# A change to a kernel

A Trainium2 kernel in raw Bass. Each change is traced through the code before it is run; then its result is given, and at the end why.

## The inputs

From the reference program:

~~~python
kernel_name = 'mk_conv_attn_hybrid_d2_conv_nhwc96_667c4a'
~~~

The reference program's inputs, by name, type and shape:

~~~text
x: float32 [8, 64, 64, 96]
L0_conv_in_proj_w: float32 [384, 96]
L0_conv_conv_w: float32 [192, 1, 3, 3]
L0_conv_conv_b: float32 [192]
L0_conv_x_proj_weight: float32 [4, 38, 192]
L0_conv_dt_projs_weight: float32 [4, 192, 6]
L0_conv_dt_projs_bias: float32 [4, 192]
L0_conv_A_logs: float32 [768, 16]
L0_conv_Ds: float32 [768]
L0_conv_ln_w: float32 [192]
L0_conv_ln_b: float32 [192]
L0_conv_out_proj_w: float32 [96, 192]
L1_attn_Wqkv: float32 [96, 288]
L1_attn_bqkv: float32 [288]
L1_attn_Wff: float32 [96, 96]
L1_attn_bff: float32 [96]
L1_ffn_W1: float32 [384, 96]
L1_ffn_b1: float32 [384]
L1_ffn_W2: float32 [96, 384]
L1_ffn_b2: float32 [96]
~~~

## The kernel

This version passes the check below. Parts that the changes do not touch are left out, as marked.

~~~python
from contextlib import ExitStack
import concourse.bass as bass
import numpy as np
from concourse import mybir
F32 = mybir.dt.float32
F16 = mybir.dt.float16
BF16 = mybir.dt.bfloat16
F8 = mybir.dt.float8e5
ALU = mybir.AluOpType
ACT = mybir.ActivationFunctionType
AX_X = mybir.AxisListType.X
P = 128
B, H, W, D = 8, 64, 64, 96
L = H * W
DI, NS, RANK, K = 192, 16, 6, 4
DLO, DHI = 128, DI - 128
T = 512
NCH = L // T
NJ, CW = 4, P // 4
NG = DI // CW
NPR = NS // NJ // 2
NSTEP = NPR * NG
NCOL = 2 * NSTEP
HALF, TB = T // 2, 64
NB = HALF // TB
RUN = NS // NPR
# ... lines 27 to 32 left out
ROWS = T // W
TT = L // P
QT = T // P
# ... lines 36 to 44 left out
def build(nc, io, out, nb=B):
    ctx = ExitStack()
    with ctx:
# ... lines 48 to 51 left out
        ident = sb("ident", [P, P])
# ... lines 53 to 60 left out
        dsum = sb("dsum", [P, 2])
        dsk = sb("dsk", [P, 2, K])
        cb = sb("cb", [P, 2])
        gather = sb("gather", [P, CW])
# ... lines 65 to 79 left out
        u_hi = sb("u_hi", [P, L])
        y_d = sb("y_d", [P, L])
        y_hi = sb("y_hi", [P, L])
        y_a = u_lo[:, 0, :]
# ... lines 84 to 86 left out
        ps = ctx.enter_context(nc.psum_tensor("ps", [P, 8, T], F32))
        def bank(i):
            return ps[:, i, :]
# ... lines 90 to 104 left out
        pre_filled, delta_done, du_done, bc_copied = sem("pre_filled"), sem("delta_done"), sem("du_done"), sem("bc_copied")
        b_turned, bt_saved, c_written, b_written = sem("b_turned"), sem("bt_saved"), sem("c_written"), sem("b_written")
        du_turned, dut_saved = sem("du_turned"), sem("dut_saved")
        delta_loaded = [sem("delta_loaded%d" % i) for i in range(NG // 2)]
        b_loaded, c_loaded = ([sem(n + "_loaded%d" % i) for i in range(NPR)] for n in "bc")
        zeroed = sem("zeroed")
        decay_ready, drive_ready, scan_done = sem("decay_ready"), sem("drive_ready"), sem("scan_done")
        state_saved, weighted, summed, y_saved = sem("state_saved"), sem("weighted"), sem("summed"), sem("y_saved")
# ... lines 113 to 118 left out
        e_tp, e_tc, e_at, e_x2 = (sem("e_" + n) for n in ("tp", "tc", "at", "x2"))
# ... lines 120 to 123 left out
        def wait_apart(eng, s, value):
            eng.wait_ge(s, value)
            eng.sem_inc(passed, 1)
# ... lines 127 to 129 left out
        cv = Carve()
# ... lines 131 to 143 left out
        w_o = cvw(2 * D).rearrange("p (z d) -> p z d", d=D)
        lnw, lnb = cvw(2), cvw(2)
        DUPW = ROWS * 2 * W + 72
        dup_b = [[y_d[:, 0:DUPW], y_d[:, DUPW:2 * DUPW]], [y_d[:, 2 * DUPW:3 * DUPW], y_hi[:, 0:DUPW]]]
        cv = Carve()
        delta_rep = cv(NG * T).rearrange("p (g t) -> p g t", t=T)
        c_rep = [cv(2 * T) for _ in range(NPR)]
        b_diag = [cv(NB * PITCH).rearrange("p (k w) -> p k w", w=PITCH) for _ in range(NPR)]
# ... lines 152 to 158 stand in the diff
        f_dram = [nc.dram_tensor("b_runs%d" % par, (2 * FLEN,), F32, kind="Internal").ap() for par in range(2)]
        c_dram = [nc.dram_tensor("c_rows%d" % par, (NS, T), F32, kind="Internal").ap() for par in range(2)]
        cv = Carve()
        cv(TT * D)
        x1 = cv(TT * D).rearrange("p (t d) -> p t d", d=D)
        dup_d, dup_a, dup_h = ([cv(DUPW) for _ in range(2)] for _ in range(3))
        y_sh = [cv(T, DHI) for _ in range(2)]
        yv = [[cv(T), cv(T, DHI)] for _ in range(2)]
        sqv = [[cv(T), cv(T, DHI)] for _ in range(2)]
        zv = [[cv(T), cv(T, DHI)] for _ in range(2)]
# ... lines 169 to 172 left out
        cv = Carve()
# ... lines 174 to 193 left out
        assert cv.at <= XT_AT
        x_dram = io["x"].rearrange("b (t p) d -> b p t d", p=P)
        out_dram = out.rearrange("b (c q p) d -> b p c q d", p=P, q=QT)
        def rotated(tile, rows, pitch, start):
            return tile[rows, bass.ds(start, ROWS * pitch)].rearrange("p (r s) -> p r s", s=pitch)[:, :, 0:W]
        def doubled(ap):
            return ap[:, 0:ROWS * 2 * W].rearrange("p (r w) -> p r w", w=2 * W)
        def wide(v, tokens):
            return v[:, tokens].unsqueeze(2).to_broadcast([P, tokens.stop - tokens.start, D])
        def seq_rows(ap, r0):
            return ap.rearrange("p (w h) -> p h w", h=H)[:, bass.ds(r0, ROWS), :]
        NPIECE, UNITS, THIRDS = 4, 3 * (NCH // 2), 3
        SMALL, G_AT, T1_AT, KV_AT, N1_AT, M_AT = 3, 0, D + 1, 2 * D + 1, 3 * D + 1, 4 * D + 1
# ... lines 207 to 215 stand in the diff
            return slice(h * HALF + k * TB, h * HALF + (k + 1) * TB)
        class Chunk:
            def __init__(self, b, kk, c, first=False):
                self.b, self.kk, self.c, self.first = b, kk, c, first
                self.k = K_ORDER[kk]
                self.rev, self.dir = self.k >= 2, self.k % 2
                self.r0 = DHI * self.dir
                self.d0 = DHI - self.r0
                self.t0 = ((NCH - 1 - c) if self.rev else c) * T
                self.par = None
                self.early = isinstance(c, int) and kk == 0 and c < 2
            def n(self, per, local):
                return self.b * (K * NCH * per) + (self.kk * NCH + self.c) * per + local
            def saved(self, local):
                return self.b * (K * (NCH - 1) * NSTEP) + self.kk * (NCH - 1) * NSTEP + local
        def chunks(eng, b, body, pre):
            def at(kk, c, par, first=False):
                ch = Chunk(b, kk, c, first)
                ch.par = par
                return ch
            order = [at(kk, c, c % 2, kk == 0 and c == 0) for kk in range(K) for c in range(NCH)] + [None, None]
            pre(order[0], order[1])
            for ch, nx, then in zip(order, order[1:], order[2:]):
                body(ch, nx, then, 0 if ch.c == 0 else 1 if ch.c + 1 < NCH else 2)
        @block.sync
        def _(sp):
            loads = [(ident, "ident"), (gmat, "gmat"),
                     (gather, "gather"), (hmask, "hmask"),
# ... lines 244 to 252 left out
            for dst, name in loads:
                sp.dma_start(dst if isinstance(dst, bass.AP) else dst[:, :], io[name]).then_inc(w_loaded, 16)
            for par in range(2):
                sp.sem_inc(stored[par], 16)
            sp.wait_ge(w_prep, 4)
            for par in range(2):
                for h in range(2):
                    sp.dma_start(f_dram[par][h * FLEN:(h + 1) * FLEN].rearrange("(p f) -> p f", p=P), zeros).then_inc(zeroed, 16)
            sp.wait_ge(zeroed, 16 * 2 * 2)
            sp.drain().then_inc(phase_done, 1)
            sp.wait_ge(phase_done, ENGINES)
            def load_part(b, c):
                sp.dma_start(xtok[:, c * QT:(c + 1) * QT, :], x_dram[bass.ds(b, 1), :, c * QT:(c + 1) * QT, :].rearrange("o p t d -> p (o t) d"))\
                    .then_inc(x_loaded, 16)
            def load_x(sp, b):
                for c in range(NCH):
                    load_part(b, c)
            def image(b, f):
                def prepare(ch):
                    par = ch.par
                    wait_apart(sp, bc_copied, ch.n(1, 1))
                    if not ch.early:
                        for pr in range(NPR):
                            wait_apart(sp, c_loaded[pr], ch.n(16 * NJ, -16 * NJ))
                            wait_apart(sp, b_loaded[pr], ch.n(16, -16))
                    sp.dma_start(c_dram[par], bc_raw[ch.d0 + NS:ch.d0 + 2 * NS, :]).then_inc(c_written, 16)
# ... lines 279 to 285 stand in the diff
                        wait_apart(sp, b_written, ch.n(16 * 2, 16 * 2))
                        rows = f_dram[par].rearrange("(p w) -> p w", w=TROW)[:, pr * NB * PITCH:(pr + 1) * NB * PITCH]
                        sp.dma_start(b_diag[pr].rearrange("p k w -> p (k w)"), rows).then_inc(b_loaded[pr], 16)
                    def load_c(pr):
                        if not ch.first:
                            wait_apart(sp, weighted, ch.n(NSTEP, (pr + 1) * NG - NSTEP))
                        wait_apart(sp, c_written, ch.n(16, 16))
                        rows = c_dram[par][pr * RUN:(pr + 1) * RUN, :].rearrange("(j a) t -> j (a t)", a=2)
                        for j in range(NJ):
                            sp.dma_start(c_rep[pr][j * CW:(j + 1) * CW, :], rows[j:j + 1, :].to_broadcast([CW, 2 * T])).then_inc(c_loaded[pr], 16)
                    def load_delta(i):
                        if not ch.first:
                            wait_apart(sp, decay_ready, ch.n(NCOL, 2 * max(s + 1 for s in range(NG, NSTEP) if GROUPS[s] // 2 == i) - NCOL))
                        wait_apart(sp, delta_done, ch.n(2, 2))
                        r0 = 2 * CW * i
                        for g in range(2):
                            for j in range(NJ):
                                sp.dma_start(delta_rep[j * CW:(j + 1) * CW, 2 * i + g, :], t_l[1][r0 + g * CW:r0 + (g + 1) * CW, :]).then_inc(delta_loaded[i], 16)
# ... lines 304 to 309 left out
                chunks(sp, b, lambda ch, nx, then, kind: prepare(nx) if nx else None, lambda ch, nx: prepare(ch))
                rendezvous(sp, b, 1)
                load_x(sp, b)
                wait_apart(sp, x_loaded, (b * 2 + 2) * (16 * NCH))
                if f is not None:
                    for c in range(NCH):
                        wait_apart(sp, d_x1, b * NCH + c + 1)
                        load_part(f, c)
                rendezvous(sp, b, 2)
                for m in range(NCH // 2):
                    for par in range(2):
                        sp.wait_ge(f_fin, b * NCH + m * 2 + (par + 1))
                        sp.dma_start(out_dram[bass.ds(b, 1), :, bass.ds(m * 2 + par, 1), :, :].rearrange("o p c q d -> p (o c q) d"), fin[par])\
                            .then_inc(stored[par], 16)
                for par in range(2):
                    wait_apart(sp, stored[par], b * (8 * NCH) + (8 * NCH + 16))
# ... lines 326 to 333 left out
        def _(pool):
# ... lines 335 to 339 left out
            for t in range(9):
                pool.tensor_tensor(wconv[:, t, 0:DLO], w_in[:, 0:DLO], w_cw[:, t, 0:DLO], ALU.mult).then_inc(w_prep, 1)
                for z in range(2):
                    pool.tensor_tensor(wconv[:, t, DLO + z * DHI:DLO + (z + 1) * DHI], w_in[:, DLO:DI], w_cw[:, t, DLO:DI],
                                       ALU.mult).then_inc(w_prep, 1)
# ... lines 345 to 352 left out
            def image(b, f):
                def times_u(ch, v):
                    pool.wait_ge(delta_done, ch.n(2, v + 1))
                    if not (ch.first and v == 0):
                        pool.wait_ge(du_turned, ch.n(2, v))
                    cols = bass.ds(ch.t0, T)
                    in_time = lambda ap: ap.rearrange("p (h k t) -> p h k t", h=2, k=NB)
                    pool.tensor_tensor(du.rearrange("p (k h t) -> p h k t", h=2, k=NB), in_time(t_l[v]),
                                       in_time(u_lo[:, ch.dir, cols] if v else u_hi[:, cols]), ALU.mult).then_inc(du_done, 1)
                def pre(ch, nx):
                    for v in range(2):
                        times_u(ch, v)
                def body(ch, nx, then, kind):
                    for s in range(NSTEP):
                        pool.wait_ge(scan_done, ch.n(NSCAN, 2 * s + 2))
                        if kind != 2:
                            pool.wait_ge(state_saved, ch.saved(ch.c * NSTEP + (s + 1)))
                        if s % NG == 0:
                            pool.wait_ge(c_loaded[s // NG], ch.n(16 * NJ, 16 * NJ))
                        h = hst[s].rearrange("p a t -> p (a t)")
                        pool.tensor_tensor(h, h, c_rep[s // NG], ALU.mult).then_inc(weighted, 1)
                        if nx:
                            if s == 4:
                                times_u(nx, 0)
                            if s == 6:
                                times_u(nx, 1)
                chunks(pool, b, body, pre)
                rendezvous(pool, b, 1)
                def double_hi(r):
                    n, p = b * NCH + r, r % 2
                    wait_apart(pool, d_y, n * 2 + 2)
                    if r >= 2:
                        wait_apart(pool, d_shift, n - 1)
                    for h in range(2):
                        pool.tensor_copy(doubled(dup_h[p])[:, :, h * W:(h + 1) * W], seq_rows(y_hi[:, :], r * ROWS)).then_inc(d_duph, 1)
                def gate(r):
# ... lines 389 to 391 left out
                    for z in range(2):
                        pool.tensor_tensor(yv[p][z], yv[p][z], zv[p][z], ALU.mult).then_inc(d_g, 1)
                def inverse_deviation(r):
                    n, tokens = b * NCH + r, slice(r * QT, (r + 1) * QT)
# ... lines 396 to 410 left out
                def scale_rest(ln):
# ... lines 412 to 414 left out
                    pool.tensor_tensor(xa[:, remaining, 0:D], cen[:, remaining, :], wide(sm[3], remaining), ALU.mult).then_inc(e_xa_rest, 1)
# ... lines 416 to 432 left out
        def _(act):
# ... lines 434 to 436 left out
            act.activation(negA[:], negA[:], ACT.Copy, scale=-1.0).then_inc(w_act, 1)
            act.activation(wz[:, :], w_in[:, DI:2 * DI], ACT.Copy).then_inc(w_act, 1)
# ... lines 439 to 441 left out
            def copy_turned(f):
                for c in range(NCH):
                    act.wait_ge(xpose, f * NCH + c + 1)
                    act.activation(xT_img[:, ROWS * c + 1:ROWS * (c + 1) + 1, 1:W + 1],
                                   bank(c % 2)[0:D, :].rearrange("p (r w) -> p r w", w=W), ACT.Copy).then_inc(xt_copied, 1)
# ... lines 447 to 458 left out
            def silu_hi(f, r2, par):
# ... lines 460 to 462 left out
                half = slice(par * DHI, (par + 1) * DHI)
                src = bank(1)[half, :].rearrange("p (r w) -> p r w", w=W)
                for to in (slice(0, DHI), slice(DHI, P)):
                    for h in range(2):
                        act.activation(doubled(dup_b[par][1][to, :])[:, :, h * W:(h + 1) * W], src, ACT.Silu, bias=cb[half, 1:2])\
                            .then_inc(conv_silu, 1)
            def image(b, f):
                def softplus(ch, v):
                    act.wait_ge(pre_filled, ch.n(2, v + 1))
                    if not ch.first:
                        act.wait_ge(du_done, ch.n(2, v - 1))
                        for i in ((0, 1) if v else (2,)):
                            act.wait_ge(delta_loaded[i], ch.n(32 * NJ, 0))
                    act.activation(t_l[v], bank(HI_BANK + v), ACT.Softplus, bias=dtb[:, 1 - v, ch.k:ch.k + 1]).then_inc(delta_done, 1)
                def copy_bc(ch):
                    act.wait_ge(pre_filled, ch.n(2, 1))
                    if not ch.first:
                        act.wait_ge(c_written, ch.n(16, 0))
                        act.wait_ge(b_turned, ch.n(1, 0))
                    r = slice(ch.d0, ch.d0 + 2 * NS)
                    act.activation(bc_raw[r, :], bank(HI_BANK)[r, :], ACT.Copy).then_inc(bc_copied, 1)
                def save_bt(ch):
# ... lines 485 to 491 stand in the diff
                        act.wait_ge(drive_ready, ch.n(NSTEP, -NSTEP))
                    w, d = ((DHI, slice(DLO, DI)), (DLO, slice(0, DLO)))[v]
                    act.activation(du_t[ch.par][:, :, d], bank(HI_BANK + v)[:, 0:NB * w].rearrange("p (k d) -> p k d", d=w), ACT.Copy).then_inc(dut_saved, 1)
                def load_delta(ch, g):
                    if not ch.first:
                        wait_apart(act, decay_ready, ch.n(NCOL, 2 * (NG + 2) - NCOL))
                    wait_apart(act, delta_done, ch.n(2, 1))
                    r = slice(ch.r0 + (g - 4) * CW, ch.r0 + (g - 3) * CW)
                    for j in range(NJ):
                        act.dma_start(delta_rep[j * CW:(j + 1) * CW, g, :], t_l[0][r, :]).then_inc(delta_loaded[2], 16)
                def pre(ch, nx):
                    copy_bc(ch)
                    softplus(ch, 0)
                    softplus(ch, 1)
# ... lines 506 to 508 left out
                    save_du(ch, 0)
                    save_du(ch, 1)
                    for s in range(AHEAD):
                        decays(ch, s)
                def save_state(ch, s):
                    act.wait_ge(scan_done, ch.n(NSCAN, 2 * s + 2))
                    col = 0 if ch.rev else T - 1
                    act.activation(state[:, 2 * s:2 * s + 2], hst[s][:, :, col], ACT.Copy).then_inc(state_saved, 1)
# ... lines 517 to 523 stand in the diff
                        i = g * NJ + 2 * pr + a
                        act.activation(hst[s][:, a, :], delta_rep[:, g, :], ACT.Exp,
                                       scale=negA[:, ch.k, i:i + 1]).then_inc(decay_ready, 1)
                def body(ch, nx, then, kind):
                    for s in range(NSTEP):
                        if s == 0:
                            if kind != 0:
                                before = Chunk(ch.b, ch.kk, ch.c - 1)
                                before.par = 1 - ch.par
                                save_state(before, NSTEP - 1)
                        elif kind != 2:
                            save_state(ch, s - 1)
                        if nx:
                            if s == 2:
                                copy_bc(nx)
                            if s == 9:
                                save_du(nx, 0)
                            if s == 10:
                                save_du(nx, 1)
                        if s + AHEAD < NSTEP:
                            decays(ch, s + AHEAD)
                        elif nx:
                            decays(nx, s + AHEAD - NSTEP)
                        if nx and s == 4:
                            save_bt(nx)
                            softplus(nx, 0)
                            softplus(nx, 1)
                            load_delta(nx, 4)
                        if nx and s == 5:
                            load_delta(nx, 5)
                chunks(act, b, body, pre)
                rendezvous(act, b, 1)
                def double(r, half):
                    n, p = b * NCH + r, r % 2
                    act.wait_ge(d_y, n * 2 + 1)
                    dst, src = ((dup_d[p], y_d[:, :]), (dup_a[p], y_a))[half]
                    for h in range(2):
                        act.activation(doubled(dst)[:, :, h * W:(h + 1) * W], seq_rows(src, r * ROWS), ACT.Copy).then_inc(d_dup, 1)
                def shift(r):
# ... lines 563 to 565 left out
                    act.activation(y_sh[p].rearrange("p (r w) -> p r w", w=W),
                                   rotated(dup_h[p], slice(DHI, P), 2 * W + 1, r * ROWS), ACT.Copy).then_inc(d_shift, 1)
# ... lines 568 to 571 left out
                def gates(r):
                    n, p = b * NCH + r, r % 2
                    for z in range(2):
                        act.wait_ge(d_z, n * 2 + z + 1)
                        act.activation(zv[p][z], bank(4 * p + 1 + z)[0:(P, DHI)[z], :], ACT.Silu).then_inc(d_sz, 1)
# ... lines 577 to 581 left out
                def save_bypass(r):
                    n, p = b * NCH + r, r % 2
                    act.wait_ge(d_pb, n + 1)
                    act.activation(o_b[p], bank(4 * p + 1)[0:D, :], ACT.Copy).then_inc(d_ob, 1)
                def save_out(r):
                    n, p = b * NCH + r, r % 2
                    act.wait_ge(d_pw, n + 1)
                    act.activation(o_w[p], bank(4 * p + 3)[0:D + 1, :], ACT.Copy).then_inc(d_ow, 1)
# ... lines 590 to 621 left out
                def save_gram():
                    act.wait_ge(e_sm, b * 5 + 1)
                    act.activation(g_sb, small(D + 1, G_AT, D + 1), ACT.Copy).then_inc(e_smc, 1)
                def save_keyed():
                    act.wait_ge(e_sm, b * 5 + 2)
                    act.activation(t1_sb, small(D + 1, T1_AT, D), ACT.Copy).then_inc(e_smc, 1)
                def save_folded():
                    act.wait_ge(e_sm, b * 5 + 4)
                    act.activation(n1_sb, small(D, N1_AT, D), ACT.Copy).then_inc(e_smc, 1)
                def save_turned(m):
                    for p in range(2):
                        act.wait_ge(e_tp, b * NCH + m * 2 + (p + 1))
                        act.activation(xaT[p], bank(5 + p)[0:D + 1, :], ACT.Copy).then_inc(e_tc, 1)
                def quantize(c2):
                    for p in range(2):
                        wait_apart(act, f_tp, b * NCH + c2 * 2 + p + 1)
                        act.activation(qx[p], bank(3 + p)[0:D, :], ACT.Copy, saturate=False).then_inc(f_qx, 1)
                def save_up(c2, p):
                    for m in range(FM):
                        act.wait_ge(f_h, (b * NCH + c2 * 2 + p) * FM + m + 1)
                        act.activation(y16[p][m], bank(5 + m), ACT.Copy).then_inc(f_y16, 1)
# ... lines 643 to 721 left out
        def _(pe):
            pe.wait_ge(w_loaded, 16 * N_LOADS)
            for k in range(K):
                r0 = DHI * (k % 2)
# ... lines 726 to 728 left out
                pe.matmul(bank(2 * (k % 2) + 1)[r0:r0 + DHI, 0:DI], w_dx[:, k, DLO:DI], w_dt[:, k, :], start=True, stop=True).then_inc(w_fold, 1)
# ... lines 730 to 732 left out
            def turn_image(f):
                pe.wait_ge(x_loaded, (f * 2 + 1) * (16 * NCH))
                for c in range(NCH):
                    if c >= 2:
                        pe.wait_ge(xt_copied, f * (NCH + NPIECE) + c - 1)
                    for q in range(QT):
                        mm = pe.transpose(bank(c % 2)[0:D, q * P:(q + 1) * P], xtok[:, c * QT + q, :], ident[:, :])
                    mm.then_inc(xpose, 1)
# ... lines 741 to 743 left out
            def convolve(f, unit, third):
                r2, kind = unit // 3, unit % 3
                n = f * (NCH // 2) + r2
                def tap(to, t, par, channels):
                    dy, dx = t // 3, t % 3
                    r0 = (r2 * 2 + par) * ROWS + dy
                    return pe.matmul(to.rearrange("p (r w) -> p r w", w=W), wconv[:, t, channels],
                                     xT_img[:, r0:r0 + ROWS, dx:dx + W],
# ... lines 752 to 757 left out
                for t in range(3 * third, 3 * third + 3):
                    if kind < 2:
                        mm = tap(bank(2 * kind), t, kind, slice(0, P))
                    else:
                        for par in range(2):
                            mm = tap(bank(1)[par * DHI:(par + 1) * DHI, :], t, par, slice(P, P + DHI))
                if third == 2:
                    mm.then_inc(conv_done, 1)
            def image(b, f):
                def project_lo(ch, v):
                    z = 1 - v
                    if not ch.first:
                        pe.wait_ge(dut_saved, ch.n(2, v - 1))
                    pe.matmul(bank(HI_BANK + v), xw_lo[:, ch.k, z * P:(z + 1) * P], u_lo[:, ch.dir, bass.ds(ch.t0, T)], start=True, stop=False)
                def project_hi(ch, v):
                    z = 1 - v
                    pe.matmul(bank(HI_BANK + v), xw_hi[:, ch.k, z * P:(z + 1) * P], u_hi[:, bass.ds(ch.t0, T)], start=False, stop=True).then_inc(pre_filled, 1)
                def turn_b(ch):
                    wait_apart(pe, bc_copied, ch.n(1, 1))
# ... lines 777 to 786 stand in the diff
                    r = slice(0, P) if v else slice(ch.r0, ch.r0 + DHI)
                    w = r.stop - r.start
                    for k in range(NB):
                        mm = pe.transpose(bank(HI_BANK + v)[:, k * w:(k + 1) * w], du[r, k * P:(k + 1) * P], ident[r, r])
                    mm.then_inc(du_turned, 1)
                def fill(ch, s):
                    pr, g = s // NG, GROUPS[s]
                    if s in (0, 2):
                        wait_apart(pe, dut_saved, ch.n(2, 1 + s // 2))
                    if s % NG == 0:
                        wait_apart(pe, b_loaded[pr], ch.n(16, 16))
                    if not (ch.first and s < 2):
                        wait_apart(pe, scan_done, ch.n(NSCAN, 2 * (s - 2) + 2))
                    for k in range(NB):
                        spots = b_diag[pr][:, k, :].rearrange("p (t j a) -> p j t a", j=NJ, a=2)
                        for j in range(NJ):
                            for h in range(2):
                                rows = slice(h * TB, (h + 1) * TB)
                                to = ps[j * CW:(j + 1) * CW, 2 * (s % 2) + h, k * 2 * TB:(k + 1) * 2 * TB].rearrange("p (t a) -> p t a", a=2)
                                mm = pe.matmul(to, du_t[ch.par][rows, k, g * CW:(g + 1) * CW], spots[rows, j, :, :], start=True, stop=True)
                    mm.then_inc(drive_ready, 1)
                def pre(ch, nx):
                    project_lo(ch, 0)
                    project_hi(ch, 0)
                    turn_b(ch)
                    project_lo(ch, 1)
                    project_hi(ch, 1)
                    turn_du(ch, 0)
                    turn_du(ch, 1)
                    fill(ch, 0)
                    fill(ch, 1)
                    project_lo(nx, 0)
# ... lines 819 to 831 stand in the diff
                    if not ch.first:
                        kk, c = (ch.kk, ch.c - 1) if kind else (ch.kk - 1, NCH - 1)
                        before = Chunk(ch.b, kk, c)
                        before.par = 1 - ch.par
                    for s in range(NSTEP):
                        if s + 2 < NSTEP:
                            fill(ch, s + 2)
                        elif nx:
                            fill(nx, s + 2 - NSTEP)
                        if nx:
                            if s == 0:
                                project_hi(nx, 0)
                            if s == 3:
                                project_hi(nx, 1)
                            if s == 2:
                                turn_b(nx)
                            if s == 6:
                                turn_du(nx, 0)
                            if s == 8:
                                turn_du(nx, 1)
                            if s == 9 and then:
                                project_lo(then, 0)
                        if s in SUM_SLOTS:
                            sum_states(ch, *SUM_SLOTS[s])
                        if not ch.first and s + NSTEP in SUM_SLOTS:
                            sum_states(before, *SUM_SLOTS[s + NSTEP])
# ... lines 858 to 865 stand in the diff
                def turn_x(r):
                    n, p = b * NCH + r, r % 2
                    if r >= 2:
                        pe.wait_ge(d_ow, n - 1)
                    for q in range(QT):
                        mm = pe.transpose(bank(4 * p + 3)[0:D, q * P:(q + 1) * P], xtok[:, r * QT + q, :], ident[:, :])
                    mm.then_inc(d_xt, 1)
                def project_z(r):
# ... lines 874 to 880 left out
                    pe.matmul(bank(4 * p + 2)[0:DHI, :], wz[:, DLO:DI], xn[p], start=True, stop=True).then_inc(d_z, 1)
                def mean(r):
# ... lines 883 to 887 left out
                    pe.matmul(bank(4 * p), avg[0:DHI, :], yv[p][1], start=False, stop=True).then_inc(d_mean, 1)
                def project_bypass(r):
# ... lines 890 to 892 left out
                    pe.matmul(bank(4 * p + 1)[0:D, :], wo_b[0:DHI, 1, :], zv[p][1], start=False, stop=True).then_inc(d_pb, 1)
                def project_out(r):
# ... lines 895 to 897 left out
                    for z in range(2):
                        r_z = slice(0, (P, DHI)[z])
                        pe.matmul(bank(4 * p + 3)[0:D, :], wo_w[r_z, z, :], yv[p][z], start=(z == 0), stop=(z == 1))
                        mm = pe.matmul(bank(4 * p + 3)[D:D + 1, :], avg[r_z, 0:1], sqv[p][z], start=(z == 0), stop=(z == 1))
                    mm.then_inc(d_pw, 1)
                def turn_out(r):
# ... lines 904 to 906 left out
                    for q in range(QT):
                        mm = pe.transpose(bank(4 * p)[:, q * D:(q + 1) * D], o_b[p][:, q * P:(q + 1) * P], ident[0:D, 0:D])
                    mm.then_inc(d_tb, 1)
                    pe.wait_ge(d_ow, n + 1)
                    for q in range(QT):
                        mm = pe.transpose(bank(4 * p + 2)[:, q * (D + 1):(q + 1) * (D + 1)], o_w[p][:, q * P:(q + 1) * P], ident[0:D + 1, 0:D + 1])
                    mm.then_inc(d_tw, 1)
# ... lines 914 to 933 left out
                def gram():
                    pe.wait_ge(e_xa, b * 3 + 2)
                    pe.wait_ge(e_xa_rest, b * 2 + 1)
                    for t in range(TT):
                        mm = pe.matmul(small(D + 1, G_AT, D + 1), xa[:, t, :], xa[:, t, :], start=(t == 0), stop=(t == TT - 1))
                    mm.then_inc(e_sm, 1)
# ... lines 940 to 951 left out
                def turn_tokens(m):
                    for p in range(2):
# ... lines 954 to 956 left out
                        for q in range(QT):
                            mm = pe.transpose(bank(5 + p)[0:D + 1, q * P:(q + 1) * P], xa[:, (2 * m + p) * QT + q, :], ident[:, :])
                        mm.then_inc(e_tp, 1)
                def attend(m):
                    if m == 0:
                        pe.wait_ge(e_smc, b * 5 + 5)
                    for p in range(2):
# ... lines 964 to 967 left out
                        for q in range(QT):
                            mm = pe.matmul(bank((7, 4)[p])[:, q * D:(q + 1) * D], xaT[p][:, q * P:(q + 1) * P], m_sb, start=True, stop=True)
                        mm.then_inc(e_at, 1)
                def turn_normed(c2):
# ... lines 972 to 974 left out
                    for p in range(2):
                        if c2:
                            pe.wait_ge(f_o16, b * NCH + 2 * c2 + p - 1)
                        for q in range(QT):
                            mm = pe.transpose(bank(3 + p)[0:D, q * P:(q + 1) * P], xa[:, (2 * c2 + p) * QT + q, 0:D], ident[:, :])
# ... lines 980 to 987 left out
                def down(c2, p):
                    n = b * NCH + 2 * c2 + p
                    wait_apart(pe, f_qh, n * FM + FM)
                    for q in range(QT):
                        for m in range(FM):
                            mm = pe.matmul(bank(3 + p)[:, q * D:(q + 1) * D], qh[p][m][:, q * P:(q + 1) * P], w2q[:, m, :],
# ... lines 994 to 1036 left out
        def _(dve):
            dve.wait_ge(w_loaded, 16 * N_LOADS)
            dve.wait_ge(w_prep, 3)
            for k in range(K):
                r0 = DHI * (k % 2)
                dve.wait_ge(w_fold, 2 * k + 2)
                for bk, xw, r in ((2 * (k % 2), xw_lo, slice(0, P)), (2 * (k % 2) + 1, xw_hi, slice(r0, r0 + DHI))):
                    src = bank(bk)
                    dve.tensor_copy(xw[r, k, 0:DLO], src[r, 0:DLO]).then_inc(w_foldc, 1)
                    dve.tensor_copy(xw[r, k, P + r0:P + r0 + DHI], src[r, DLO:DI]).then_inc(w_foldc, 1)
            dve.tensor_reduce(dsum[:, :], dsk[:], AX_X, ALU.add).then_inc(w_foldc, 1)
# ... lines 1048 to 1051 left out
            for z in range(2):
                r = slice(0, (DLO, DHI)[z])
                for dst, by in ((wo_w, lnw), (wo_b, lnb)):
                    dve.tensor_scalar(dst[r, z, :], w_o[r, z, :], by[r, z:z + 1], None, ALU.mult).then_inc(w_foldc, 1)
            dve.wait_ge(w_foldc, 4 * K + 9)
            dve.memset(y_hi[:, :], 0.0).then_inc(w_foldc, 1)
# ... lines 1058 to 1063 left out
            def group_stats(f):
# ... lines 1065 to 1070 left out
                dve.scalar_tensor_tensor(gmv[:, 1:2], gmv[:, 0:1], gmv[:, 0:1], gmv[:, 1:2], ALU.mult, ALU.add).then_inc(gn_v, 1)
# ... lines 1072 to 1074 left out
                dve.scalar_tensor_tensor(gsm[:, 5:6], gsm[:, 0:1], gsm[:, 0:1], gsm[:, 1:2], ALU.mult, ALU.subtract).then_inc(gn_v, 1)
                dve.tensor_scalar(gsm[:, 7:8], gsm[:, 0:1], -1.0, None, ALU.mult).then_inc(gn_minus, 1)
                dve.wait_ge(gn_v, f * 5 + 4)
                dve.tensor_scalar(gsm[:, 6:7], gsm[:, 5:6], -1.0, EPS_GN, ALU.mult, ALU.add).then_inc(gn_v, 1)
                dve.wait_ge(gn_minus, f + 1)
                dve.wait_ge(gn_std, f + 1)
                dve.tensor_scalar(gsm[:, 4:5], gsm[:, 7:8], gsm[:, 3:4], None, ALU.mult).then_inc(gn_nb, 1)
            def place_lo(f, r2, par):
# ... lines 1083 to 1085 left out
                dve.tensor_copy(seq_rows(u_lo[:, 0, :], h0), rotated(dup_b[par][0], slice(0, P), 2 * W + 1, h0)).then_inc(u_placed, 1)
                dve.tensor_copy(seq_rows(u_lo[:, 1, :], h0), rotated(dup_b[par][0], slice(0, P), 2 * W - 1, W - h0)).then_inc(u_placed, 1)
            def place_hi(f, r2, par):
                n = f * (NCH // 2) + r2
                h0 = (2 * r2 + par) * ROWS
                up_half, down_half = slice(0, DHI), slice(DHI, P)
                dve.wait_ge(conv_silu, n * 12 + (12 + 4 * (par + 2)))
                dve.tensor_copy(seq_rows(u_hi[up_half, :], h0), rotated(dup_b[par][1], up_half, 2 * W + 1, h0)).then_inc(u_placed, 1)
                dve.tensor_copy(seq_rows(u_hi[down_half, :], h0), rotated(dup_b[par][1], down_half, 2 * W - 1, W - h0)).then_inc(u_placed, 1)
# ... lines 1095 to 1113 stand in the diff
                        if kind:
                            dve.wait_ge(state_saved, ch.saved(ch.c * NSTEP + (s + 1 - NSTEP)))
                        dve.wait_ge(drive_ready, ch.n(NSTEP, s + 1))
                        for a in range(2):
                            if s == 5 and a == 1 and not ch.first:
                                kk, c = (ch.kk, ch.c - 1) if kind else (ch.kk - 1, NCH - 1)
                                add_sums(Chunk(ch.b, kk, c))
                            dve.wait_ge(decay_ready, ch.n(NCOL, 2 * s + a + 1))
                            before = 0.0 if kind == 0 else state[:, 2 * s + a:2 * s + a + 1]
                            dve.tensor_tensor_scan(hst[s][:, a, :][:, flip], hst[s][:, a, :][:, flip], drive(s % 2)[:, :, a][:, flip],
                                                   before, ALU.mult, ALU.add).then_inc(scan_done, 1)
                    if nx is None:
                        add_sums(ch)
                chunks(dve, b, body, lambda ch, nx: None)
# ... lines 1128 to 1130 left out
                def unrotate(r):
                    n, p = b * NCH + r, r % 2
                    dve.wait_ge(d_dup, n * 4 + 4)
                    dve.tensor_tensor(r3(yv[p][0]), rotated(dup_d[p], slice(0, P), 2 * W - 1, W - r * ROWS),
                                      rotated(dup_a[p], slice(0, P), 2 * W + 1, r * ROWS), ALU.add).then_inc(d_y, 1)
                    dve.wait_ge(d_shift, n + 1)
                    dve.tensor_tensor(r3(yv[p][1]), rotated(dup_h[p], slice(0, DHI), 2 * W - 1, W - r * ROWS), r3(y_sh[p]), ALU.add).then_inc(d_y, 1)
                def center(r):
                    n, p = b * NCH + r, r % 2
                    dve.wait_ge(d_mean, n + 1)
                    for z in range(2):
                        dve.tensor_tensor(yv[p][z], yv[p][z], bank(4 * p)[0:(P, DHI)[z], :], ALU.subtract).then_inc(d_cen, 1)
                def collect(r):
# ... lines 1144 to 1146 left out
                    dve.tensor_scalar(var_t[:, tokens].unsqueeze(2),
                                      bank(4 * p + 2)[:, 0:QT * (D + 1)].rearrange("p (q d) -> p q d", d=D + 1)[:, :, D:D + 1],
                                      EPS_LN, None, ALU.add).then_inc(d_varc, 1)
                    dve.wait_ge(d_tb, n + 1)
                    dve.tensor_tensor(x1[:, tokens, :], bank(4 * p)[:, 0:QT * D].rearrange("p (q d) -> p q d", d=D),
                                      xtok[:, tokens, :], ALU.add).then_inc(d_xb, 1)
# ... lines 1153 to 1169 left out
                def token_mean(ln):
                    dve.tensor_reduce(sm[0], x1, AX_X, ALU.add).then_inc(e_v, 1)
                    dve.wait_ge(e_v, b * 8 + ln * 4 + 1)
                    dve.tensor_scalar(sm[2], sm[0], 1.0 / D, None, ALU.mult).then_inc(e_v1, 1)
# ... lines 1174 to 1176 left out
                def token_variance(ln):
                    dve.wait_ge(e_sqr, b * 4 + ln * 2 + 2)
                    dve.tensor_reduce(sm[0], xa[:, :, 0:D], AX_X, ALU.add).then_inc(e_v, 1)
                    dve.wait_ge(e_v, b * 8 + ln * 4 + 3)
                    dve.tensor_scalar(sm[1], sm[0], 1.0 / D, EPS_LN, ALU.mult, ALU.add).then_inc(e_v, 1)
                def scale_most(ln):
                    dve.wait_ge(e_rs, b * 2 + ln + 1)
                    dve.tensor_tensor(xa[:, most, 0:D], cen[:, most, :], wide(sm[3], most), ALU.mult).then_inc(e_xa, 1)
                def mask_heads():
                    dve.wait_ge(e_sm, b * 5 + 3)
                    dve.tensor_tensor(kv_sb, small(D, KV_AT, D), hmask[:, :], ALU.mult).then_inc(e_smc, 1)
                def save_mixed():
                    dve.wait_ge(e_sm, b * 5 + 5)
                    dve.tensor_copy(m_sb[0:D, :], small(D, M_AT, D))
                    dve.tensor_tensor(m_sb[D:D + 1, :], bank(SMALL)[D:D + 1, M_AT:M_AT + D], bff[D:D + 1, :], ALU.add).then_inc(e_smc, 1)
                def add_attention(m):
                    for p in range(2):
# ... lines 1194 to 1196 left out
                        dve.tensor_tensor(xc, bank((7, 4)[p])[:, 0:QT * D].rearrange("p (q d) -> p q d", d=D), xc, ALU.add).then_inc(e_x2, 1)
# ... lines 1198 to 1287 left out
def layouts(a):
# ... lines 1289 to 1296 left out
    for k in range(K):
        r0 = DHI * (k % 2)
        d0 = DHI - r0
        bc_lo[:, k, d0:d0 + 2 * NS] = xp[k, rows, :DLO].T
        bc_hi[r0:r0 + DHI, k, d0:d0 + 2 * NS] = xp[k, rows, DLO:].T
    gather = np.tile(np.eye(CW, dtype=f), (NJ, 1))
# ... lines 1303 to 1336 left out
~~~

## The check

Each version is built for the chip and then run in the instruction-level simulator with its race detector on. The run must end, and the outputs must be finite and agree with the reference within bounds. A version can fail by a data race, a semaphore race, a deadlock, NaN or inf, wrong values, a read of memory that it has not written, or a refusal by the build. The simulator fills memory that was never written with NaN and refuses most reads of bytes that still belong to an earlier tile. The race detector takes semaphore waits and drains, with what follows from them, as order. Queue order serves between TensorE's matmuls and transposes, except in the row-tile case below; on another engine it does not order a compute instruction's write after an earlier compute instruction's read, whatever the distance. It also counts as data races, when nothing orders them, two engines on one PSUM bank and 32-partition quadrant, reads included; two matmuls from different row tiles of one tiling mode into one bank and quadrant; and two Pool instructions in which different Q7 cores both read or both write the same 16 partitions, the cores being counted from each operand's start partition. A wait on an engine's compute instruction covers its earlier compute instructions. Most reads of SBUF or PSUM bytes last written under another tensor's name are refused, padding included.

## Change 1, to the kernel above

~~~diff
--- before.py
+++ after.py
@@ -152,7 +152,7 @@
         du_t = [cv(NB * DI).rearrange("p (k d) -> p k d", d=DI) for _ in range(2)]
         du, bc_raw = cv(T), cv(T)
         t_l = [cv(T) for _ in range(2)]
-        b_t = cv(2 * NB * NS).rearrange("p (h i n) -> p h i n", h=2, n=RUN)
+        b_t = cv(NB * NS).rearrange("p (i n) -> p i n", n=RUN)
         state = cv(NCOL)
         hst = [cv(2 * T).rearrange("p (a t) -> p a t", t=T) for _ in range(NSTEP)]
         zeros = arena[:, ARENA - FLEN // P:ARENA]
@@ -207,9 +207,9 @@
         def small(rows, at, cols):
             return bank(SMALL)[0:rows, at:at + cols]
         Y_BANK, HI_BANK, LO_BANK = 4, 6, 7
-        SUM_SLOTS = {5: (0, 0), 7: (0, 1), 10: (1, 0), 11: (1, 1), NSTEP + 1: (2, 0), NSTEP + 3: (2, 1)}
+        SUM_SLOTS = {8: (0, 0), 9: (0, 1), NSTEP + 2: (1, 0), NSTEP + 3: (1, 1)}
+        BT_AT = HALF
         GROUPS = (4, 5, 0, 1, 2, 3) * NPR
-        BT_ROWS = slice(DHI, P)
         def drive(i):
             return ps[:, 2 * i:2 * i + 2, :].rearrange("p h w -> p (h w)").rearrange("p (t a) -> p t a", a=2)
         def steps(h, k):
@@ -279,7 +279,7 @@
                     wait_apart(sp, bt_saved, ch.n(1, 1))
                     for h in range(2):
                         spots = bass.AP(f_dram[par].tensor, f_dram[par].offset + h * FLEN, [[TROW + RUN, TB], [PITCH, NPR * NB], [1, RUN]])
-                        sp.dma_start(spots, b_t[BT_ROWS, h, :, :]).then_inc(b_written, 16)
+                        sp.dma_start(spots, b_t[h * TB:(h + 1) * TB, :, :]).then_inc(b_written, 16)
                     def load_b(pr):
                         if not ch.first:
                             wait_apart(sp, drive_ready, ch.n(NSTEP, (pr + 1) * NG - NSTEP))
@@ -485,7 +485,7 @@
                     act.wait_ge(b_turned, ch.n(1, 1))
                     if not ch.first:
                         act.wait_ge(b_written, ch.n(16 * 2, 0))
-                    act.activation(b_t[BT_ROWS], bank(Y_BANK + 1)[BT_ROWS, 0:2 * NB * NS].rearrange("p (h i n) -> p h i n", h=2, n=RUN), ACT.Copy).then_inc(bt_saved, 1)
+                    act.activation(b_t, bank(Y_BANK + 1)[:, BT_AT:BT_AT + NB * NS].rearrange("p (i n) -> p i n", n=RUN), ACT.Copy).then_inc(bt_saved, 1)
                 def save_du(ch, v):
                     act.wait_ge(du_turned, ch.n(2, v + 1))
                     if v == 0 and not ch.early:
@@ -517,7 +517,7 @@
                 def decays(ch, s):
                     pr, g = s // NG, GROUPS[s]
                     if not ch.first:
-                        act.wait_ge(summed, ch.n(3, s // 4 - 2))
+                        act.wait_ge(summed, ch.n(NPR, s // NG + 1 - NPR))
                     if pr == 0:
                         act.wait_ge(delta_loaded[g // 2], ch.n(32 * NJ, 32 * NJ))
                     for a in range(2):
@@ -777,10 +777,10 @@
                     if not ch.first:
                         wait_apart(pe, bt_saved, ch.n(1, 0))
                     r = slice(ch.d0, ch.d0 + NS)
-                    for h in range(2):
-                        for k in range(NB):
-                            to = bank(Y_BANK + 1)[BT_ROWS, h * NB * NS:(h + 1) * NB * NS].rearrange("p (q k n) -> p q k n", k=NB, n=RUN)[:, :, k, :]
-                            mm = pe.matmul(to, bc_raw[r, steps(h, k)], ident[r, ch.d0:ch.d0 + NS].rearrange("p (q n) -> p q n", n=RUN), start=True, stop=True)
+                    for k in range(NB):
+                        to = bank(Y_BANK + 1)[:, BT_AT:BT_AT + NB * NS].rearrange("p (q k n) -> p q k n", k=NB, n=RUN)[:, :, k, :]
+                        times = bc_raw[r, :].rearrange("p (h k t) -> p h k t", h=2, k=NB)[:, :, k, :]
+                        mm = pe.matmul(to, times, ident[r, ch.d0:ch.d0 + NS].rearrange("p (q n) -> p q n", n=RUN), start=True, stop=True)
                     mm.then_inc(b_turned, 1)
                 def turn_du(ch, v):
                     wait_apart(pe, du_done, ch.n(2, v + 1))
@@ -819,13 +819,17 @@
                     project_lo(nx, 1)
                 def sum_states(ch, batch, a):
                     if batch == 0 and a == 0 and not ch.first:
-                        pe.wait_ge(y_saved, ch.n(2, 0))
-                    pe.wait_ge(weighted, ch.n(NSTEP, 4 * batch + 4))
-                    for s in range(4 * batch, 4 * batch + 4):
+                        pe.wait_ge(y_saved, ch.n(3, 0))
+                    pe.wait_ge(weighted, ch.n(NSTEP, NG * (batch + 1)))
+                    first, last = batch == 0 and a == 0, batch == NPR - 1 and a == 1
+                    for s in range(NG * batch, NG * (batch + 1)):
                         g = GROUPS[s]
-                        bk, row = (Y_BANK, CW * g) if g < 4 else (Y_BANK + 1, CW * (g - 4))
-                        mm = pe.matmul(bank(bk)[row:row + CW, :], gather[:, :], hst[s][:, a, :],
-                                       start=(s < NG and a == 0), stop=(s >= NG and a == 1))
+                        if g < 4:
+                            mm = pe.matmul(bank(Y_BANK)[g * CW:(g + 1) * CW, :], gather[:, :], hst[s][:, a, :], start=first, stop=last)
+                        else:
+                            for h in range(2):
+                                row = h * DHI + (g - 4) * CW
+                                mm = pe.matmul(bank(Y_BANK + 1)[row:row + CW, 0:HALF], gather[:, :], hst[s][:, a, h * HALF:(h + 1) * HALF], start=first, stop=last)
                     if a == 1:
                         mm.then_inc(summed, 1)
                 def body(ch, nx, then, kind):
@@ -858,8 +862,8 @@
                         if s == NSTEP - 1 and then:
                             project_lo(then, 1)
                     if nx is None:
-                        sum_states(ch, 2, 0)
-                        sum_states(ch, 2, 1)
+                        sum_states(ch, NPR - 1, 0)
+                        sum_states(ch, NPR - 1, 1)
                 chunks(pe, b, body, pre)
                 rendezvous(pe, b, 1)
                 wait_apart(pe, x_loaded, (b * 2 + 2) * (16 * NCH))
@@ -1095,19 +1099,23 @@
             def image(b, f):
                 def add_sums(ch):
                     cols = bass.ds(ch.t0, T)
-                    r, low = slice(ch.r0, ch.r0 + DHI), slice(0, DHI)
-                    lo, hi = (y_d[:, cols], y_a[:, cols])[ch.dir], y_hi[r, cols]
-                    dve.wait_ge(summed, ch.n(3, 3))
+                    r = slice(ch.r0, ch.r0 + DHI)
+                    lo = (y_d[:, cols], y_a[:, cols])[ch.dir]
+                    halves = [(bank(Y_BANK + 1)[h * DHI:(h + 1) * DHI, 0:HALF], bass.ds(ch.t0 + h * HALF, HALF)) for h in range(2)]
+                    dve.wait_ge(summed, ch.n(NPR, NPR))
                     if ch.kk == 0:
                         dve.scalar_tensor_tensor(lo, u_lo[:, 0, cols], dsum[:, 0:1], bank(Y_BANK), ALU.mult, ALU.add).then_inc(y_saved, 1)
-                        dve.scalar_tensor_tensor(hi, u_hi[r, cols], dsum[r, 1:2], bank(Y_BANK + 1)[low, :], ALU.mult, ALU.add).then_inc(y_saved, 1)
+                        for part, at in halves:
+                            dve.scalar_tensor_tensor(y_hi[r, at], u_hi[r, at], dsum[r, 1:2], part, ALU.mult, ALU.add).then_inc(y_saved, 1)
                     elif ch.kk == 2:
                         dve.tensor_copy(lo, bank(Y_BANK)).then_inc(y_saved, 1)
-                        dve.tensor_copy(hi, bank(Y_BANK + 1)[low, :]).then_inc(y_saved, 1)
+                        for part, at in halves:
+                            dve.tensor_copy(y_hi[r, at], part).then_inc(y_saved, 1)
                     else:
-                        dve.wait_ge(y_saved, ch.n(2, 0))
+                        dve.wait_ge(y_saved, ch.n(3, 0))
                         dve.tensor_tensor(lo, bank(Y_BANK), lo, ALU.add).then_inc(y_saved, 1)
-                        dve.tensor_tensor(hi, bank(Y_BANK + 1)[low, :], hi, ALU.add).then_inc(y_saved, 1)
+                        for part, at in halves:
+                            dve.tensor_tensor(y_hi[r, at], part, y_hi[r, at], ALU.add).then_inc(y_saved, 1)
                 def body(ch, nx, then, kind):
                     flip = slice(None, None, -1) if ch.rev else slice(None)
                     for s in range(NSTEP):
~~~

### Trace

1. The hunks in order, with NPR=2, NG=6, NSTEP=12, HALF=256, TB=64, NB=4, NS=16, RUN=8:
 - `b_t` shrinks from 128 to 64 columns and becomes `[128, i, n]`.
 - `SUM_SLOTS` becomes {8:(0,0), 9:(0,1), 14:(1,0), 15:(1,1)}. `BT_AT`=256 is new and `BT_ROWS` goes.
 - The two sp stores read `b_t[h*64:(h+1)*64]` into `f_dram`.
 - `save_bt` reads bank 5, all 128 partitions, columns 256..319.
 - `decays` waits `summed` in units of 2 per chunk.
 - `turn_b` writes bank 5, all partitions, columns 256..319, in four matmuls.
 - `sum_states` has two batches of six steps. Groups 4 and 5 go to bank 5, rows h*64+(g-4)*32, columns 0..255. Its `y_saved` unit is 3.
 - The tail calls use batch 1.
 - `add_sums` waits `summed` 2 per chunk, reads bank 5 in two row halves, and increments `y_saved` three times.

2. Layout of `turn_b`. `times` is `[16, h, t]` for one k, 128 stationary columns, so output partition h*64+t holds time h*256+k*64+t. Output columns for fixed k are q*32+k*8+n with q<2, n<8, all within 64. `b_t` then has i=q*4+k. The store sends partitions h*64.. to `[TB, NPR*NB, RUN]` = 64x8x8, the same 4096 elements. Layout closes. Both row ranges of `bc_raw` (d0=0 or 64) hit the same quadrants in successive chunks. `wait_apart(pe, bt_saved, ch.n(1, 0))` stands between them, and `bt_saved` follows `b_turned`, so the row tiles are ordered.

3. Layout of the sums. g=4 gives rows 0..31 and 64..95; g=5 gives 32..63 and 96..127. Each quadrant is met once per (batch, a) by each half. `add_sums` maps half h to rows h*64..h*64+63 and to columns `ch.t0 + h * HALF` of `y_hi`. Values are placed correctly if the accumulation is whole.

4. Counts. `summed` rises once per batch (a==1), 2 per chunk. `decays` for s=0..5 waits `ch.n(2,-1)`, meaning the previous chunk's batch 0; s=6..11 waits `ch.n(2,0)`. These match the hst slots that each batch read. `y_saved` rises 1+2=3 per chunk in all three branches, and both printed waits use 3. The counts close.

5. Could the new slots deadlock? In the body of chunk c, PE at s=2 and 3 issues sums of batch 1 of c-1, waiting `weighted` 12 of c-1. By s=2 PE has issued fills up to step 4 of c. Those weights need scans of c-1, whose fills are long issued. ACT's step 6 decays of c need that batch, which needs nothing later. PE s=8 waits `weighted` 6 of c, and fills up to step 10 are issued by then. No cycle shows in the printed lines.

6. Does `turn_b` disturb an open accumulation? Sums of chunk 0: batch 0 is issued at s=8 and 9 of body 0, with start=True at a==0 only. Batch 1 is issued in body 1 at s=2 and 3 with start=False. In body 1 at s=2 the code reaches `turn_b(nx)` first, then `sum_states(before, *SUM_SLOTS[14])`. `turn_b` has `start=True` into bank 5, output partitions 0..127. The Trainium skill's PSUM page states that `first_mm` clears the bits of the whole 2 KiB bank on each quadrant written, whatever columns it names. Columns 0..255 therefore lose their bits while batch 0's partial sum is there. The next start=False matmul of g=4 or 5 overwrites. Batch 0 of the upper 64 channels is lost for every chunk that has a later `turn_b`. Formerly `turn_b` stayed in rows 64..127 and the sums in rows 0..63. On the chip this is a certain value error.

7. Bank 5 between engines: is PE against ACT ordered? `save_bt(nx)` is in ACT's s=4, after `decays(ch, 4+AHEAD)`. With AHEAD at least 2 that decay waits for `summed` of the previous chunk, so the batch 1 writes come first. `AHEAD` is in a left-out part, so this pair stays open. The following write, sums of ch batch 0 at PE s=8, waits `weighted` 6. Pool's s=5 multiply comes after `times_u(nx, 0)` at s=4, which waits `delta_done` of nx. `softplus(nx, 0)` stands after `save_bt(nx)` on ACT, and a wait on a compute instruction covers its engine's earlier compute instructions. That side closes.

8. DVE against ACT on bank 5: is it ordered? Take body 1, nx = chunk 2. DVE at s=5, a=1 calls `add_sums` for chunk 0 and reads bank 5, rows 0..63 and 64..127. ACT at s=4 reads bank 5 in `save_bt` of chunk 2, all partitions.
 - Could DVE be behind ACT? Its waits so far are `drive_ready` for step 5, `decay_ready` for step 5 a=0, `state_saved` for step 5 of chunk 0, and `summed` 2. The fill of step 5 is at PE s=3 and waits `scan_done`. The step 5 decays are issued at ACT s=5-AHEAD, before `save_bt` for any AHEAD of at least 1, and ACT's pre loop needs AHEAD positive to prepare steps. `summed` 2 comes from PE s=3, and PE has waited only `bt_saved` of chunk 1 there. None implies `bt_saved` of chunk 2.
 - Could ACT be behind DVE? It waits `b_turned` of chunk 2, `b_written` of chunk 1, `scan_done` of step 3 and `summed`. None implies `y_saved` of chunk 0.
 Nothing printed orders the pair. The two reads share bank 5 and all four quadrants, and the check counts reads against reads. Before the change ACT used rows 64..127 and DVE rows 0..63, different quadrants.

9. Remaining reads: sp's store of `b_t` waits `bt_saved`, and ACT's overwrite waits `b_written` 32 per chunk, so `b_t` closes. DVE's three bank reads are protected from chunk 1's batch 0 sums by `pe.wait_ge(y_saved, ch.n(3, 0))`. Left-out readers of `y_saved`, if any, cannot be checked.

10. Ranking. Two faults are firm: the lost partial sums of step 6, and the unordered DVE and ACT reads of bank 5 from body 1 on. The second depends on missing semaphore order rather than on timing. The forecast is a data race in the form of a PSUM bank conflict, with wrong values behind it.

Verdict before the run: it fails with a data race (chance of passing: 3 in 100).

### Result

The version was refused by the build.

~~~text
AssertionError: matmul: the stationary operand (lhsT) lowers to [[25568, 16], [256, 2], [1, 64]], which must be a [K, M] pattern with exactly one free dimension (got 3 dims including the partition dim); slice or rearrange lhsT so its free dims merge (the compiler back end: "RHS AP can only have one free dimension")
  line 867, in image: chunks(pe, b, body, pre)
  line 237, in chunks: pre(order[0], order[1])
  line 811, in pre: turn_b(ch)
  line 783, in turn_b: mm = pe.matmul(to, times, ident[r, ch.d0:ch.d0 + NS].rearrange("p (q n) -> p q n", n=RUN), start=True, stop=True)
~~~

## Trying a fix

The message refuses `times` in `turn_b`: 16 partitions, then h as [256, 2] and t as [1, 64]. At fixed k the halves lie 256 columns apart, so 128 stationary columns cannot merge. The line `times = bc_raw[r, :].rearrange(...)` set it off; a matmul per half into its own 64 rows supplies the same layout. Steps 6 and 8 also hold: `turn_b` needs a place after batch 1 and `y_saved` of the previous chunk, before batch 0. Moving it to s=4 orders both accesses. It also removes its `bc_copied` wait from before batch 1, which `decays` may need first. Likewise, batch 0's end at s=9 follows `project_lo(then, 0)` and ACT's `save_du(nx, 0)`; likely `AHEAD` above 3 makes `decays(nx, 0)` close a cycle, so slots 6 and 7 serve.

~~~diff
--- before.py
+++ after.py
@@ -208,5 +208,5 @@
             return bank(SMALL)[0:rows, at:at + cols]
         Y_BANK, HI_BANK, LO_BANK = 4, 6, 7
-        SUM_SLOTS = {8: (0, 0), 9: (0, 1), NSTEP + 2: (1, 0), NSTEP + 3: (1, 1)}
+        SUM_SLOTS = {6: (0, 0), 7: (0, 1), NSTEP + 2: (1, 0), NSTEP + 3: (1, 1)}
         BT_AT = HALF
         GROUPS = (4, 5, 0, 1, 2, 3) * NPR
@@ -778,8 +778,8 @@
                         wait_apart(pe, bt_saved, ch.n(1, 0))
                     r = slice(ch.d0, ch.d0 + NS)
-                    for k in range(NB):
-                        to = bank(Y_BANK + 1)[:, BT_AT:BT_AT + NB * NS].rearrange("p (q k n) -> p q k n", k=NB, n=RUN)[:, :, k, :]
-                        times = bc_raw[r, :].rearrange("p (h k t) -> p h k t", h=2, k=NB)[:, :, k, :]
-                        mm = pe.matmul(to, times, ident[r, ch.d0:ch.d0 + NS].rearrange("p (q n) -> p q n", n=RUN), start=True, stop=True)
+                    for h in range(2):
+                        for k in range(NB):
+                            to = bank(Y_BANK + 1)[h * TB:(h + 1) * TB, BT_AT:BT_AT + NB * NS].rearrange("p (q k n) -> p q k n", k=NB, n=RUN)[:, :, k, :]
+                            mm = pe.matmul(to, bc_raw[r, steps(h, k)], ident[r, ch.d0:ch.d0 + NS].rearrange("p (q n) -> p q n", n=RUN), start=True, stop=True)
                     mm.then_inc(b_turned, 1)
                 def turn_du(ch, v):
@@ -848,5 +848,7 @@
                             if s == 3:
                                 project_hi(nx, 1)
-                            if s == 2:
+                            if s == 4:
+                                if not ch.first:
+                                    pe.wait_ge(y_saved, ch.n(3, 0))
                                 turn_b(nx)
                             if s == 6:
~~~

Each stationary operand is now 64 adjacent columns, so the build should accept it. `turn_b` stands outside every open sum group, and `b_turned` carries the DVE reads before ACT's read. Batch 0 at s=6 still waits `weighted` 6, which follows `save_bt(nx)`. DVE's s=5 needs fills up to 5 and decays issued by ACT's s=4, so the new wait closes no printed cycle. Left-out waits on `y_saved` or `summed` and the value of `AHEAD` remain the risk. Chance of passing: 77 in 100.

The patched version passed the check.

The run confirms that the patched version builds and ends with matching values and no reported race; it was not run on a chip. The patch cures the stationary operand fault. Moving `turn_b` behind `y_saved` orders it after batch 1 and `add_sums` of the previous chunk. The new slots 6 and 7 rest on a guess at the left-out `AHEAD`. No run tested the move of `turn_b` or the slots alone, so no run shows either to be necessary; the need for the move rests on the reading in steps 6 and 8.

## Why change 1 failed

The deciding rule comes from the build's message: a matmul's stationary operand must have exactly one free dimension. Before the change each call took `steps(h, k)`, a slice of `TB` adjacent columns, so the operand had one.

A second rule would have applied once the build accepted the version. By the Trainium skill's PSUM page, `first_mm` clears the bits of the whole bank in each quadrant written. Formerly `turn_b` and the sums used different quadrants of bank 5, which kept both the bits and the engines' reads apart.

On a chip. The build refuses this version, so no program exists and nothing reaches a chip.

The trace in hindsight. Step 2 went wrong. It counted "128 stationary columns" and closed with "Layout closes". It checked which time each column holds, but assumed that any pattern of 128 columns can be stationary. Writing out `[:, :, k, :]` as step and count would have shown the gap between the halves.

Step 10 consequently ranked a race first, although a build refusal precedes any simulation.

Step 3 also misstates the quadrants: per (batch, a) each quadrant of bank 5 is met once in all, half 0 in rows 0..63 and half 1 in rows 64..127, and not by each half. Its placement of the values is unaffected.

Step 6's cleared bits and step 8 hold on recount, but the failing version never ran, so no message shows either. The patched version removes both: `turn_b` runs after batch 1 and `y_saved`, and before the next batch 0.

Step 5 found no cycle in the printed lines, but it did not follow `project_lo(then, 0)` at PE's s=9 to `save_du(nx, 0)` at ACT's s=9, nor `turn_b(nx)` at PE's s=2 to `copy_bc(nx)` at ACT's s=2. Whether either wait closes a cycle depends on the left-out `AHEAD`, and no run decided it.

To carry over. When a change merges several matmuls by rearranging the stationary operand, write that operand out as step and count pairs and check that its free dimensions merge into one, before tracing values or order.
